# A change to a kernel

A Trainium2 kernel in Tile for eight cores. Each change is traced through the code before it is run; then its result is given, and at the end why.

## The inputs

From the reference program:

~~~python
kernel_name = 'mk_adj_preln_d1_adj_256_d006ec'
_drawn_inputs = setup_float32
def setup_float32(seed: int = 0):
    np.random.seed(seed)
    _w = jnp.asarray
    def _rec_inputs():
        import jax
        import jax.numpy as jnp
        _gk = jax.random.key(0)
        x = -0.000929 + 1 * jax.random.normal(jax.random.fold_in(_gk, 1), (8192, 256), jnp.float32)
        _a = jax.random.bernoulli(jax.random.fold_in(_gk, 2), 0.00390625, (8192, 8192))
        _a = jnp.logical_or(_a, jnp.swapaxes(_a, -1, -2))
        _a = jnp.logical_or(_a, jnp.eye(8192, dtype=bool))
        _af = _a.astype(jnp.float32)
        _af = _af * jax.random.uniform(jax.random.fold_in(_gk, 3), (8192, 8192), jnp.float32, 0.05, 1)
        adj = _af
        return x, adj
    x, adj = _rec_inputs()
    def _L0_gnn_setup():
        import jax, jax.numpy as jnp
        import numpy as np
        N = 4096
        IN = 256
        H = 8
        D = 32
        ALPHA = 0.2
        key = jax.random.key(0)
        ks = jax.random.split(key, 9)
        xav = lambda k, sh: jax.random.normal(k, sh, jnp.float32) * np.float32(np.sqrt(2.0 / (sh[0] + sh[-1])))
        return {'x': jax.random.normal(ks[0], (N, IN), jnp.float32), 'adj_matrix': jax.random.uniform(ks[1], (N, N), jnp.float32), 'W': xav(ks[2], (H * D, IN)), 'We': xav(ks[3], (H, 1)), 'be': jnp.zeros((H,), jnp.float32), 'a_src': xav(ks[4], (H, D)), 'a_dst': xav(ks[5], (H, D)), 'Wr': xav(ks[6], (H * D, IN)), 'br': jnp.zeros((H * D,), jnp.float32)}
    _L0_gnn_all = _L0_gnn_setup()
    _L0_gnn_in = {k: v for k, v in _L0_gnn_all.items() if k in ('W', 'We', 'be', 'a_src', 'a_dst', 'Wr', 'br', )}
    del _L0_gnn_all
    return {
        "x": x,
        "adj": adj,
        "L0_gnn_W": _L0_gnn_in["W"],
        "L0_gnn_We": _L0_gnn_in["We"],
        "L0_gnn_be": _L0_gnn_in["be"],
        "L0_gnn_a_src": _L0_gnn_in["a_src"],
        "L0_gnn_a_dst": _L0_gnn_in["a_dst"],
        "L0_gnn_Wr": _L0_gnn_in["Wr"],
        "L0_gnn_br": _L0_gnn_in["br"],
    }
def setup_float32(seed=0):
    import zlib
    import numpy as np
    out = dict(_drawn_inputs(seed))
    spreads = {'L0_gnn_be': (0.0, 0.8), 'L0_gnn_br': (0.0, 0.1)}
    factors = {'L0_gnn_We': 4.996, 'L0_gnn_a_src': 3.188}
    for name, (base, spread) in spreads.items():
        noise = np.random.default_rng([zlib.crc32(name.encode()), seed]).standard_normal(out[name].shape)
        drawn = base * np.exp(spread * noise) if base else spread * noise
        out[name] = jnp.asarray(drawn.astype(out[name].dtype))
    for name, factor in factors.items():
        out[name] = (out[name] * factor).astype(out[name].dtype)
    return out
def setup_inputs():
    return {k: jnp.asarray(v).astype(jnp.bfloat16) for k, v in setup_float32(0).items()}
~~~

## The kernel

This version passes the check below.

~~~python
import numpy as np
import ml_dtypes
import concourse.bass as bass
from concourse import mybir
from concourse.kernels.custom_comms.mesh import tile_mesh_allgather_device
BF = mybir.dt.bfloat16
F32 = mybir.dt.float32
U16 = mybir.dt.uint16
U32 = mybir.dt.uint32
I32 = mybir.dt.int32
A = mybir.AluOpType
AF = mybir.ActivationFunctionType
AX = mybir.AxisListType
H, D, C, NI, P = 8, 32, 256, 8, 128
NL = 12
RW = 272
TOFF = 264
KC = 2048
GROUP = [list(range(8))]
def input_shard_spec():
    s = ("core_a", "core_b", "hbm")
    return {"x": (s, None), "adj": (s, None)}
def kernel(tc, ins, outs):
    nc = tc.nc
    x, adj = ins["x"], ins["adj"]
    W, We, be = ins["L0_gnn_W"], ins["L0_gnn_We"], ins["L0_gnn_be"]
    a_src, a_dst = ins["L0_gnn_a_src"], ins["L0_gnn_a_dst"]
    Wr, br = ins["L0_gnn_Wr"], ins["L0_gnn_br"]
    out = outs[0]
    bf = ml_dtypes.bfloat16
    def rows(ap, s, r):
        return ap[s * 512:(s + 1) * 512, :].rearrange("(p r) c -> r p c", r=4)[r]
    with tc.sbuf_pool(name="const", bufs=1) as cp:
        ident = cp.tile([P, P], BF, name="ident")
        nc.sync.dma_start(ident[:], nc.inline_tensor(np.eye(P).astype(bf), name="c_ident")[:, :])
        blk = np.zeros((P, 2, H), np.float32)
        for t in range(2):
            for p in range(P):
                blk[p, t, (t * P + p) // D] = 1
        blkc = cp.tile([P, 2, H], BF, name="blkc")
        nc.scalar.dma_start(blkc[:], nc.inline_tensor(blk.astype(bf), name="c_blk")[:, :, :])
        ones1 = cp.tile([1, P], BF, name="ones1")
        nc.vector.memset(ones1[:], 1.0)
        wew = cp.tile([P, H], BF, name="wew")
        nc.sync.dma_start(wew[:], We[:, :].rearrange("h o -> o h").to_broadcast([P, H]))
        beb = cp.tile([P, H], BF, name="beb")
        nc.sync.dma_start(beb[:], be[:].unsqueeze(0).to_broadcast([P, H]))
        brr = cp.tile([1, C], BF, name="brr")
        nc.sync.dma_start(brr[:], br[:].unsqueeze(0))
        sres = cp.tile([P, NI, H], F32, name="sres")
        resid = cp.tile([P, NI, C], BF, name="resid")
        HT = cp.tile([P, 16, 4, RW], BF, name="HT")
        key = [cp.tile([P, KC], F32, name=f"key{c}") for c in range(8192 // KC)]
        for c, k in enumerate(key):
            nc.gpsimd.iota(k[:].bitcast(I32), [[1, KC]], base=c * KC, channel_multiplier=0)
        lkall = cp.tile([P, NI, 16], F32, name="lkall")
        f8all = cp.tile([P, NI, 8], F32, name="f8all")
        onesc = cp.tile([P, 1], BF, name="onesc")
        nc.vector.memset(onesc[:], 1.0)
        zero = cp.tile([P, H, 33], BF, name="zero")
        nc.vector.memset(zero[:], 0.0)
        wkey = cp.tile([P, P], F32, name="wkey")
        nc.gpsimd.iota(wkey[:].bitcast(I32), [[1, P]], base=0, channel_multiplier=0)
        def const(name, arr, dt):
            t = cp.tile(list(arr.shape), dt, name=name)
            nc.gpsimd.dma_start(t[:], nc.inline_tensor(arr, name="c_" + name)[tuple([slice(None)] * arr.ndim)])
            return t
        pi = np.arange(P)
        jrev = const("jrev", np.eye(P)[::-1].astype(bf), BF)
        selw = np.zeros((P, 8, P), np.float32)
        for e in range(8):
            for l in range(4):
                cc, g = np.arange(l * 32, l * 32 + 32), np.arange(32)
                selw[e * 4 + l, e, cc] = 1
                selw[32 + l * 8 + e, e, cc] = -(31 - 2 * g)
                selw[64 + l * 8 + e, e, cc] = -1
                selw[96, e, cc] = -(g * g // 16 * 16)
                selw[97, e, cc] = -(g * g % 16)
        selw = const("selw", selw.astype(bf), BF)
        gcol = const("gcol", (pi % 32)[:, None].astype(np.float32), F32)
        OHs = cp.tile([P, 4, 4, 8, P], BF, name="OHs")
        rq = [cp.tile([P, 4, H, P], BF, name=f"rq{k}") for k in range(2)]
        segw = const("segw", np.repeat(np.arange(1, 65, dtype=np.float32)[None], P, 0), F32)
        rowb = const("rowb", np.stack([((it // 4) * 512 + pi * 4 + it % 4) * 64.0 - 1 for it in range(NI)], 1).astype(np.float32), F32)
        shl = cp.tile([P, NI, H], BF, name="shl")
        wd = cp.tile([P, H, P], BF, name="wd")
        for h in range(H):
            nc.vector.tensor_tensor(wd[:, h, :], ident[:], wew[:, h:h + 1].to_broadcast([P, P]), A.mult)
        adjw = adj[:, :].rearrange("r (s w) -> (r s) w", w=P)
        with tc.tile_pool(name="dr", bufs=1, space=bass.MemoryType.DRAM) as dr, \
                tc.sbuf_pool(name="wa", bufs=2) as wa:
            NC = 8192 // KC
            T = [{} for _ in range(NI)]
            def hi(ap, n):
                return ap.bitcast(BF).rearrange("p (e t) -> p e t", t=2)[:, :, 1]
            def lo(ap):
                return ap.bitcast(U16).rearrange("p (e t) -> p e t", t=2)[:, :, 0]
            def a_load(it):
                T[it]["at"] = []
                for c in range(NC):
                    at = wa.tile([P, KC], BF, name="at", bufs=4)
                    nc.sync.dma_start(at[:], rows(adj, it // 4, it % 4)[:, c * KC:(c + 1) * KC])
                    T[it]["at"].append(at)
            def a_key(it, c):
                nc.gpsimd.tensor_copy(hi(key[c][:], KC), T[it]["at"][c][:])
            def a_max(it, s):
                if s == 0:
                    T[it]["cand"] = wa.tile([P, 64, 8], F32, name="cand", bufs=1)
                c, o = divmod(s * P, KC)
                nc.vector.max(T[it]["cand"][:, s, :], key[c][:, o:o + P])
            def a_win(it):
                t = T[it]
                cand = t["cand"]
                fl = wa.tile([P, 64], F32, name="fl")
                nc.vector.scalar_tensor_tensor(
                    fl[:], cand[:].bitcast(BF).rearrange("p s (e t) -> p s e t", t=2)[:, :, 7, 1], 0.0, segw[:], A.is_gt, A.mult)
                f8 = f8all[:, it, :]
                nc.vector.max(f8, fl[:])
                sg = wa.tile([P, 1], F32, name="sg")
                nc.vector.tensor_scalar(sg[:], f8all[:, it, 0:1], 1.0, None, A.max)
                wix = wa.tile([P, 1], U32, name="wix")
                nc.vector.tensor_tensor(wix[:], sg[:], rowb[:, it:it + 1], A.add)
                so = wa.tile([P, 1], F32, name="so")
                nc.vector.tensor_scalar(so[:], sg[:], 1.0, 128.0, A.subtract, A.mult)
                win = wa.tile([P, P], BF, name="win")
                nc.gpsimd.indirect_dma_start(win[:], None, adjw, bass.IndirectOffsetOnAxis(ap=wix[:], axis=0))
                t["so"], t["win"] = so, win
                t["mk"] = wa.tile([P, P], F32, name="mk")
                t["cand2"] = wa.tile([P, 520], F32, name="cand2", bufs=1)
            def a_merge(it, s):
                t = T[it]
                cs = t["cand"][:, s * 4:(s + 1) * 4, :].rearrange("p a e -> p (a e)")
                m8 = t["mk"][:, s * 8:(s + 1) * 8]
                nc.vector.max(m8, cs)
                nc.vector.match_replace(t["cand2"][:, s * 32:(s + 1) * 32], m8, cs, 0.0)
            def a_left(it):
                t = T[it]
                nc.vector.tensor_copy(hi(wkey[:], P), t["win"][:])
                w8 = wa.tile([P, 8], F32, name="w8")
                nc.vector.max(w8[:], wkey[:])
                wk2 = wa.tile([P, P], F32, name="wk2")
                nc.vector.match_replace(wk2[:], w8[:], wkey[:], 0.0)
                c2 = t["cand2"][:, 512:520]
                nc.vector.max(c2, wk2[:])
                nc.vector.tensor_scalar(lo(c2), lo(c2), t["so"][:, 0:1], None, A.add)
                nc.vector.tensor_copy(f8all[:, it, 2:3], hi(c2, 8)[:, 7:8])
                lk = lkall[:, it, :]
                nc.vector.max(lk[:, 0:8], t["cand2"][:])
                nc.vector.match_replace(t["cand2"][:], lk[:, 0:8], t["cand2"][:], 0.0)
                nc.vector.max(lk[:, 8:16], t["cand2"][:])
                t["lk"] = lk[:, 0:NL]
            with tc.sbuf_pool(name="pro", bufs=1) as pr, \
                    tc.tile_pool(name="prps", bufs=2, space=bass.MemoryType.PSUM) as pp:
                xs = pr.tile([P, NI, C], BF, name="xs")
                for it in range(NI):
                    (nc.sync, nc.scalar)[it % 2].dma_start(
                        xs[:, it, :], rows(x, it // 4, it % 4))
                wsb = pr.tile([P, 2, C], BF, name="wsb")
                nc.sync.dma_start(wsb[:], W[:, :].rearrange("(t p) c -> p t c", p=P))
                wrsb = pr.tile([P, 2, C], BF, name="wrsb")
                nc.scalar.dma_start(wrsb[:], Wr[:, :].rearrange("(t p) c -> p t c", p=P))
                acol = pr.tile([P, 2, 2], BF, name="acol")
                nc.sync.dma_start(acol[:, :, 0:1], a_dst[:, :].rearrange("(t h) d -> (h d) t", t=2).unsqueeze(2))
                nc.scalar.dma_start(acol[:, :, 1:2], a_src[:, :].rearrange("(t h) d -> (h d) t", t=2).unsqueeze(2))
                a_load(0)
                for c in range(NC):
                    if c < 2:
                        nc.scalar.activation(hi(key[c][:], KC), T[0]["at"][c][:], AF.Copy)
                    else:
                        a_key(0, c)
                rw = pr.tile([P, 2, C + 32], BF, name="rw")
                wrT = pr.tile([P, 2, C], BF, name="wrT")
                for src, dst in ((wsb, rw), (wrsb, wrT)):
                    pt = pp.tile([P, 2, C], BF, name="pt", tag="pt")
                    for ch in range(2):
                        for t in range(2):
                            nc.tensor.transpose(pt[:, ch, t * P:(t + 1) * P], src[:, t, ch * P:(ch + 1) * P], ident[:])
                    nc.vector.tensor_copy(dst[:, :, 0:C], pt[:])
                Am = pr.tile([P, 2, 2, H], BF, name="Am")
                for t in range(2):
                    for k in range(2):
                        nc.vector.tensor_tensor(Am[:, t, k, :], blkc[:, t, :],
                                                acol[:, t, k:k + 1].to_broadcast([P, H]), A.mult)
                for ch in range(2):
                    pa = pp.tile([P, 16], F32, name="pa")
                    for t in range(2):
                        nc.tensor.matmul(pa[:], wsb[:, t, ch * P:(ch + 1) * P], Am[:, t], start=t == 0, stop=t == 1)
                    nc.vector.tensor_copy(rw[:, ch, C:C + 16], pa[:])
                    nc.vector.tensor_tensor(rw[:, ch, C + 16:C + 32], pa[:], rw[:, ch, C:C + 16], A.subtract)
                st = pr.tile([P, NI, 6], F32, name="st")
                mv = pr.tile([P, NI, 2], F32, name="mv")
                rs = pr.tile([P, NI], F32, name="rs")
                nb = pr.tile([P, NI], F32, name="nb")
                for g in range(2):
                    for it in range(g * 4, g * 4 + 4):
                        nc.vector.bn_stats(st[:, it, :], xs[:, it, :])
                        nc.vector.bn_aggr(mv[:, it, :], st[:, it, :])
                    gs = slice(g * 4, g * 4 + 4)
                    nc.vector.tensor_scalar(rs[:, gs], mv[:, gs, 1], 1e-5, None, A.add)
                    nc.scalar.activation(rs[:, gs], rs[:, gs], AF.Sqrt)
                    nc.vector.reciprocal(rs[:, gs], rs[:, gs])
                    nc.vector.scalar_tensor_tensor(nb[:, gs], mv[:, gs, 0], -1.0, rs[:, gs], A.mult, A.mult)
                mine = pr.tile([P, NI, RW], BF, name="mine")
                h0T = pr.tile([P, 2, NI, P], BF, name="h0T")
                nc.vector.memset(mine[:, :, 0:264].rearrange("p i (h e) -> p i h e", h=H)[:, :, :, D:D + 1], 1.0)
                for it in range(NI):
                    h0 = pr.tile([P, C], BF, name="h0", bufs=3)
                    nc.scalar.activation(h0[:], xs[:, it, :], AF.Relu, bias=nb[:, it:it + 1], scale=rs[:, it:it + 1])
                    pt = pp.tile([P, 2, P], BF, name="ph", tag="pt")
                    for ch in range(2):
                        nc.tensor.transpose(pt[:, ch, :], h0[:, ch * P:(ch + 1) * P], ident[:])
                    nc.vector.tensor_copy(h0T[:, :, it, :], pt[:])
                    ph = pp.tile([P, C + 32], F32, name="phh")
                    for ch in range(2):
                        nc.tensor.matmul(ph[:], h0T[:, ch, it, :], rw[:, ch, :], start=ch == 0, stop=ch == 1)
                    nc.scalar.activation(mine[:, it, 0:264].rearrange("p (h e) -> p h e", h=H)[:, :, 0:D],
                                         ph[:, 0:C].rearrange("p (h d) -> p h d", h=H), AF.Copy)
                    sv = pr.tile([P, 16], F32, name="sv", bufs=2)
                    nc.vector.tensor_copy(sv[:], ph[:, C + 16:C + 32])
                    nc.vector.tensor_tensor(sv[:], sv[:], ph[:, C:C + 16], A.add)
                    nc.vector.tensor_copy(mine[:, it, TOFF:TOFF + H], sv[:, 0:8])
                    nc.vector.tensor_tensor(sres[:, it, :], sv[:, 8:16], beb[:], A.add)
                    if it % 4 == 3:
                        g = it // 4
                        tile_mesh_allgather_device(
                            tc, HT[:].rearrange("p (R s) r c -> s p R (r c)", R=8)[g],
                            mine[:, g * 4:g * 4 + 4, :].rearrange("p i c -> p (i c)"), "R p f -> S p R f", replica_groups=GROUP)
                        if g == 0:
                            nc.gpsimd.memset(rq[0][96:P].rearrange("p q h n -> p (q h n)").bitcast(I32), 0x3F803F80)
                for it in range(NI):
                    pq = pp.tile([P, C], F32, name="pq", tag="pa")
                    for ch in range(2):
                        nc.tensor.matmul(pq[:], h0T[:, ch, it, :], wrT[:, ch, :], start=ch == 0, stop=False)
                    nc.tensor.matmul(pq[:], ident[:], xs[:, it, :], start=False, stop=False)
                    nc.tensor.matmul(pq[:], ones1[:], brr[:], start=False, stop=True)
                    nc.scalar.activation(resid[:, it, :], pq[:], AF.Copy)
            nc.gpsimd.memset(OHs[:].rearrange("p l q e n -> p (l q e n)").bitcast(F32), 0.0)
            nc.gpsimd.memset(rq[1][96:P].rearrange("p q h n -> p (q h n)").bitcast(I32), 0x3F803F80)
            nc.vector.tensor_copy(shl[:], sres[:])
            tab = dr.tile([8192, RW], BF, name="tab")
            for s in range(64):
                a_max(0, s)
            a_load(1)
            for c in range(NC):
                nc.scalar.activation(hi(key[c][:], KC), T[1]["at"][c][:], AF.Copy)
            for s in (0, 2, 4, 6, 8, 10, 12, 14, 1, 3, 5, 7, 9, 11, 13, 15):
                nc.scalar.dma_start(tab[s * 512:(s + 1) * 512, :].rearrange("(p r) c -> p r c", r=4), HT[:, s])
            psx = tc.tile_pool(name="ps", bufs=1, space=bass.MemoryType.PSUM)
            ps = psx.__enter__()
            wkx = tc.sbuf_pool(name="wk", bufs=2, reuse_waits="tile")
            wk = wkx.__enter__()
            def b_bits(it):
                t = T[it]
                mlo = lo(t["mk"][:])
                t1 = wk.tile([P, P], U16, name="t1")
                t2 = wk.tile([P, P], U16, name="t2")
                t3 = wk.tile([P, P], U16, name="t3")
                tg = wk.tile([P, 2, 4, 4, 8], BF, name="tg")
                nc.vector.tensor_scalar(t1[:], mlo, 5, 12, A.logical_shift_right, A.bitwise_and)
                nc.vector.tensor_scalar(t2[:], mlo, 3, None, A.bitwise_and)
                nc.vector.tensor_scalar(t3[:], mlo, 2, 31, A.logical_shift_right, A.bitwise_and)
                nc.vector.tensor_tensor(t1[:], t1[:], t2[:], A.add)
                nc.vector.tensor_copy(tg[:, 0].rearrange("p q l e -> p q e l"), t1[:].rearrange("p (q e l) -> p q e l", q=4, l=4))
                nc.vector.tensor_copy(tg[:, 1].rearrange("p q l e -> p q e l"), t3[:].rearrange("p (q e l) -> p q e l", q=4, l=4))
                t["tg"] = tg
                t["mb"] = wk.tile([P, P], BF, name="mb")
                nc.vector.tensor_scalar(t["mb"][:], hi(t["mk"][:], P), 0.0, -1e30, A.is_le, A.mult)
            def b_lix(it):
                t = T[it]
                t["lix"] = wk.tile([P, NL], U32, name="lix")
                nc.vector.tensor_copy(t["lix"][:], lo(t["lk"]))
                t["lmb"] = wk.tile([P, NL], F32, name="lmb")
                nc.vector.tensor_scalar(t["lmb"][:], hi(t["lk"], NL), 0.0, -1e30, A.is_le, A.mult)
            def b_tr(it):
                pg = ps.tile([P, 2, P], F32, name="pg", tag=f"po{(it + 1) % 2}", bufs=1)
                for k, m_ in ((0, jrev), (1, ident)):
                    nc.tensor.matmul(pg[:, k, :], T[it]["tg"][:, k].rearrange("p q l e -> p (q l e)"), m_[:],
                                     start=True, stop=True, skip_group_check=True)
                T[it]["pg"] = pg
            def b_pack(it):
                t = T[it]
                pg = t["pg"]
                pk = wk.tile([P, 32], F32, name="pk")
                pku = wk.tile([P, 32], U16, name="pku")
                pv = pg[:, 0, :].rearrange("p (e n) -> p e n", n=4)
                gT = wk.tile([P, 2, P], BF, name="gT")
                nc.vector.tensor_copy(gT[:, 0, :], pg[:, 1, :])
                nc.vector.scalar_tensor_tensor(gT[:, 1, :], gT[:, 0, :], -31.0, gT[:, 0, :], A.add, A.mult)
                nc.vector.tensor_scalar(pk[:], pv[:, :, 3], 16.0, None, A.mult)
                nc.vector.tensor_tensor(pk[:], pk[:], pv[:, :, 2], A.add)
                nc.vector.scalar_tensor_tensor(pk[:], pk[:], 16.0, pv[:, :, 1], A.mult, A.add)
                nc.vector.scalar_tensor_tensor(pku[:], pk[:], 16.0, pv[:, :, 0], A.mult, A.add)
                tgd = dr.tile([P, 32], U16, name="tgd", bufs=2)
                gd = dr.tile([2, P, P], BF, name="gd", bufs=2)
                nc.sync.dma_start(gd[:, :, :].rearrange("k p n -> p k n"), gT[:])
                nc.sync.dma_start(tgd[:, :], pku[:])
                t["tgd"], t["gd"] = tgd, gd
            def b_bcast(it):
                t = T[it]
                tagB = wk.tile([P, 4, 8, 32], U16, name="tagB", bufs=3)
                gB = wk.tile([P, 4, 8, P], BF, name="gB", bufs=1)
                for l in range(4):
                    nc.sync.dma_start(gB[l * 32:(l + 1) * 32], t["gd"][0].rearrange("(q l e) n -> l q (e n)", l=4, e=8)[l].unsqueeze(0).to_broadcast([32, 4, 8 * P]))
                for l in range(4):
                    nc.sync.dma_start(tagB[l * 32:(l + 1) * 32], t["tgd"][:, :].rearrange("(q l e) n -> l q (e n)", l=4, e=8)[l].unsqueeze(0).to_broadcast([32, 4, 256]))
                t["tagB"], t["gB"] = tagB, gB
            def b_rq(it):
                t = T[it]
                rqt = rq[it % 2]
                for k in range(2):
                    for q in range(4):
                        nc.sync.dma_start(rqt[32 + 32 * k:64 + 32 * k, q], t["gd"][k, q * 32:(q + 1) * 32, :].unsqueeze(1).to_broadcast([32, H, P]))
            def b_px(it):
                t = T[it]
                t["y"] = wk.tile([P, 128 + NL, H], F32, name="y", bufs=1)
                t["px"] = [ps.tile([P, 64, H], F32, name=f"px{b}", tag=f"px{b}", bufs=1) for b in range(2)]
            def b_px2(it, b, k):
                t = T[it]
                mhi = hi(t["mk"][:], P)
                px = t["px"][b]
                if k == 0:
                    nc.tensor.matmul(px[:], ident[:], t["mb"][:, b * 64:(b + 1) * 64].unsqueeze(2).to_broadcast([P, 64, H]),
                                     start=True, stop=False)
                elif k <= 1:
                    nc.tensor.matmul(px[:], ident[:], shl[:, it, :].unsqueeze(1).to_broadcast([P, 64, H]),
                                     start=False, stop=False)
                else:
                    for h in range((k - 2) * 4, (k - 1) * 4):
                        nc.tensor.matmul(px[:, :, h], wd[:, h, :], mhi[:, b * 64:(b + 1) * 64], start=False, stop=False)
            def b_oh(it):
                t = T[it]
                gf = t["gB"][:].rearrange("p q e n -> p (q e n)")
                nc.vector.tensor_scalar(gf, gf, gcol[:, 0:1], None, A.is_equal)
                for l in range(4):
                    nc.sync.dma_start(OHs[l * 32:(l + 1) * 32, l], t["gB"][l * 32:(l + 1) * 32])
            def b_t(it, q, k):
                t = T[it]
                for e in range(k, k + 1):
                    sr = q * 8 + e
                    for l in range(4):
                        sl = sr * 4 + l
                        nc.tensor.matmul_sparse(t["px"][sl // 64][:, sl % 64, :], OHs[:, l, q, e, :], t["tagB"][:, q, e, :],
                                                HT[:, sr // 2, :, TOFF:TOFF + H], start=False, stop=sl % 64 == 63)
            def b_left(it):
                t = T[it]
                G = wk.tile([P, NL, RW], BF, name="G", bufs=1)
                for k in range(NL):
                    nc.gpsimd.indirect_dma_start(G[:, k, :], None, tab[:, :], bass.IndirectOffsetOnAxis(ap=t["lix"][:, k:k + 1], axis=0))
                t["G"] = G
            def b_xl(it):
                t = T[it]
                G = t["G"]
                xl = wk.tile([P, NL, H], F32, name="xl")
                lhi = hi(t["lk"], NL)
                nc.gpsimd.tensor_tensor(xl[:], lhi.unsqueeze(2).to_broadcast([P, NL, H]), wew[:].unsqueeze(1).to_broadcast([P, NL, H]), A.mult)
                nc.gpsimd.tensor_tensor(xl[:], xl[:], sres[:, it, :].unsqueeze(1).to_broadcast([P, NL, H]), A.add)
                nc.gpsimd.tensor_tensor(xl[:], xl[:], t["lmb"][:].unsqueeze(2).to_broadcast([P, NL, H]), A.add)
                nc.gpsimd.tensor_tensor(xl[:], xl[:], G[:, :, TOFF:TOFF + H], A.add)
                t["xl"] = xl
            def b_yl(it):
                t = T[it]
                nc.vector.scalar_tensor_tensor(t["y"][:, 128:128 + NL, :], t["xl"][:], 0.2, t["xl"][:], A.mult, A.max)
            def b_relu(it, b):
                t = T[it]
                nc.scalar.activation(t["y"][:, b * 64:(b + 1) * 64, :], t["px"][b][:], AF.Relu, scale=0.8)
            def b_y(it, b):
                t = T[it]
                yy = t["y"][:, b * 64:(b + 1) * 64, :]
                nc.vector.scalar_tensor_tensor(yy, t["px"][b][:], 0.2, yy, A.mult, A.add)
            def b_m(it):
                t = T[it]
                t["m"] = wk.tile([P, H], F32, name="m")
                nc.vector.tensor_reduce(t["m"][:], t["y"][:].rearrange("p s h -> p h s"), AX.X, A.max)
            def b_z(it):
                t = T[it]
                t["z"] = wk.tile([P, 128 + NL, H], BF, name="z", bufs=1)
                nc.vector.tensor_tensor(t["z"][:], t["y"][:], t["m"][:].unsqueeze(1).to_broadcast([P, 128 + NL, H]), A.subtract)
            def b_exp(it):
                t = T[it]
                t["pr"] = wk.tile([P, 128 + NL, H], BF, name="pr", bufs=1)
                nc.scalar.activation(t["pr"][:], t["z"][:], AF.Exp)
            def b_pT(it):
                t = T[it]
                t["ptp"] = ps.tile([P, H, P], BF, name="ptp", tag=f"po{it % 2}", bufs=1)
                for h in range(H):
                    nc.tensor.transpose(t["ptp"][:, h, :], t["pr"][:, 0:128, h], ident[:])
            def b_pTc(it):
                t = T[it]
                pT = wk.tile([P, H, P], BF, name="pT", bufs=1)
                nc.vector.tensor_copy(pT[:], t["ptp"][:])
                for q in range(4):
                    nc.sync.dma_start(rq[it % 2][0:32, q], pT[q * 32:(q + 1) * 32])
            def b_gp(it):
                t = T[it]
                t["GP"] = wk.tile([P, NL, H, 33], BF, name="GP", bufs=1)
                nc.gpsimd.tensor_tensor(t["GP"][:], t["G"][:, :, 0:264].rearrange("p k (h e) -> p k h e", h=H),
                                        t["pr"][:, 128:128 + NL, :].unsqueeze(3).to_broadcast([P, NL, H, 33]), A.mult)
            def c_start(it):
                t = T[it]
                t["po"] = ps.tile([P, H, 33], F32, name="po", tag=f"po{it % 2}", bufs=1)
                nc.tensor.matmul(t["po"][:], ident[:], zero[:], start=True, stop=False)
            def c_left(it, k):
                nc.tensor.matmul(T[it]["po"][:], ident[:], T[it]["GP"][:, k], start=False, stop=False)
            def c_sel(it, sr):
                t = T[it]
                q, e = divmod(sr, 8)
                pw = ps.tile([P, 2, 4, P], F32, name="pw", bufs=2)
                for hg in range(2):
                    nc.tensor.matmul(pw[:, hg], selw[:, e, :], rq[it % 2][:, q, hg * 4:hg * 4 + 4, :], start=True, stop=True)
                t["pw", sr] = pw
            def c_act(it, sr):
                t = T[it]
                t["wt", sr] = wk.tile([P, H, P], BF, name="wt", bufs=3)
                nc.scalar.activation(t["wt", sr][:], t["pw", sr][:].rearrange("p a h n -> p (a h) n"), AF.Relu)
            def c_mm(it, sr):
                t = T[it]
                q, e = divmod(sr, 8)
                for h in range(H):
                    nc.tensor.matmul_sparse(t["po"][:, h, :], t["wt", sr][:, h, :], t["tagB"][:, q, e, :],
                                            HT[:, sr // 2, :, h * 33:h * 33 + 33], start=False,
                                            stop=sr == 31 and h == H - 1)
            def d_fin(it):
                t = T[it]
                po = t["po"]
                rec = wk.tile([P, H], F32, name="rec")
                nc.vector.reciprocal(rec[:], po[:, :, D])
                o1 = wk.tile([P, H, D], F32, name="o1", bufs=1)
                nc.vector.tensor_tensor(o1[:], po[:, :, 0:D], rec[:].unsqueeze(2).to_broadcast([P, H, D]), A.mult)
                res = wk.tile([P, C], BF, name="res")
                nc.vector.tensor_tensor(res[:], o1[:].rearrange("p h d -> p (h d)"), resid[:, it, :], A.add)
                t["res"] = res
            def d_out(it):
                every = wk.tile([P, 8, C], BF, name="every", bufs=1)
                tile_mesh_allgather_device(tc, every[:], T[it]["res"][:], "R p f -> S p R f", replica_groups=GROUP)
                T[it]["every"] = every
            def d_store(it):
                nc.sync.dma_start(out[:, :].rearrange("(R s p r) c -> s r p R c", R=8, s=2, r=4)[it // 4, it % 4], T[it]["every"][:])
            flagi = cp.tile([1, NI + 1], I32, name="flagi")
            def f_flag():
                fa = wk.tile([P, NI, 3], F32, name="fa", bufs=1)
                nc.vector.tensor_copy(fa[:, :, 0], lkall[:].bitcast(BF).rearrange("p i (e t) -> p i e t", t=2)[:, :, NL, 1])
                nc.vector.tensor_copy(fa[:, :, 1:3], f8all[:, :, 1:3])
                fm = wk.tile([P, NI], F32, name="fm", bufs=1)
                nc.vector.tensor_reduce(fm[:], fa[:], AX.X, A.max)
                fb = wk.tile([P, NI], BF, name="fb", bufs=1)
                nc.vector.tensor_scalar(fb[:], fm[:], 0.0, None, A.is_gt)
                fev = wk.tile([P, 8, NI], BF, name="fev", bufs=1)
                tile_mesh_allgather_device(tc, fev[:], fb[:], "R p f -> S p R f", replica_groups=GROUP)
                T[0]["fev"] = fev
            def f_sum():
                pf = ps.tile([1, 64], F32, name="pf", tag="px1", bufs=1)
                nc.tensor.matmul(pf[:], onesc[:], T[0]["fev"][:].rearrange("p r f -> p (r f)"), start=True, stop=True)
                fs = wk.tile([1, NI + 1], F32, name="fs", bufs=1)
                nc.vector.tensor_reduce(fs[:, 0:NI], pf[:].rearrange("p (r i) -> p i r", r=8), AX.X, A.max)
                nc.vector.tensor_reduce(fs[:, NI:NI + 1], fs[:, 0:NI], AX.X, A.max)
                nc.vector.tensor_copy(flagi[:], fs[:])
            ET = mybir.EngineType
            with tc.manual_schedule(engines={ET.PE, ET.DVE, ET.Activation, ET.SP, ET.Pool}):
                ev = {}
                def at_(u, f, *a):
                    ev.setdefault(int(u), []).append((f, a))
                for m in range(NI):
                    A0, B0, D0 = 64 * (m - 2) - (7 if m > 1 else 0), 64 * (m - 1), 64 * (m + 1)
                    if m > 1:
                        at_(max(A0 - 62, -155 + m), a_load, m)
                        for c in range(NC):
                            at_(max(A0 + (-36, -35, -22, -5)[c], -150), a_key, m, c)
                    for s in range(64 if m else 0):
                        at_(A0 - 14 + s * 0.57, a_max, m, s)
                    at_(A0 + 23, a_win, m)
                    for s in range(16):
                        at_(A0 + 24 + s * 0.64, a_merge, m, s)
                    at_(A0 + 35, b_bits, m)
                    at_(B0 - 20 if m > 1 else A0 + 36, a_left, m)
                    at_(B0 - 19 if m > 1 else A0 + 37, b_lix, m)
                    at_(A0 + 39, b_tr, m)
                    at_(A0 + 41, b_pack, m)
                    at_(B0 - (0 if m else 26), b_left, m)
                    at_(B0 - (24 if m > 1 else 18), b_bcast, m)
                    at_(B0 - (11.5 if m > 1 else 10) if m else B0 + 20, b_oh, m)
                    at_(B0 - (4 if m else 20), b_px, m)
                    for b in range(2):
                        for k in range(4):
                            at_(B0 - (4 if m else 20) + (b * 4 + k) * 0.8, b_px2, m, b, k)
                    at_(B0 + (1 if m else -17), b_rq, m)
                    for q in range(4):
                        for k in range(8):
                            at_(B0 + 2 + (8 * q + k) * 0.9 if m else B0 + 21 + (8 * q + k) * 0.35, b_t, m, q, k)
                    S0 = B0 - (5 if m else 0)
                    at_(S0 + 33 if m else S0 + 24, b_xl, m)
                    at_(S0 + 37, b_yl, m)
                    at_(S0 + 38, b_relu, m, 0)
                    at_(S0 + 39, b_relu, m, 1)
                    at_(S0 + 41, b_y, m, 0)
                    at_(S0 + 42, b_y, m, 1)
                    at_(S0 + 43, b_m, m)
                    at_(S0 + 44, b_z, m)
                    at_(S0 + 51, b_exp, m)
                    at_(S0 + 52, b_gp, m)
                    at_(S0 + 54, b_pT, m)
                    at_(S0 + 56, b_pTc, m)
                    at_(D0 + 3, d_fin, m)
                    at_(D0 + 17, d_out, m)
                    at_(D0 + 31, d_store, m)
                at_(64 * 6 + 18, f_flag)
                at_(64 * 6 + 45, f_sum)
                for U in range(-160, 64 * (NI + 1) + 2):
                    n, u = divmod(U, 64)
                    k, odd = divmod(U, 2)
                    if not odd and 0 <= k < 32 * NI:
                        if k == 0:
                            c_sel(0, 0)
                        if k % 32 == 0:
                            c_start(k // 32)
                        c_act(*divmod(k, 32))
                    if not odd and 0 <= k <= 32 * NI:
                        if k + 1 < 32 * NI:
                            c_sel(*divmod(k + 1, 32))
                        if k:
                            c_mm(*divmod(k - 1, 32))
                    for f, a in ev.get(U, []):
                        f(*a)
                    if 0 <= n < NI:
                        if 30 <= u < 30 + NL:
                            c_left(n, u - 30)
            wkx.__exit__(None, None, None)
            psx.__exit__(None, None, None)
        flag = nc.values_load(flagi[0:1, NI:NI + 1], min_val=0, max_val=4096)
        with tc.If(flag > 0):
            with tc.sbuf_pool(name="dn", bufs=1) as dp:
                sel = dp.tile([H, H, P], BF, name="sel")
                nc.gpsimd.dma_start(sel[:], nc.inline_tensor(
                    np.repeat(np.eye(H)[:, :, None], P, 2).astype(bf), name="c_sel")[:, :, :])
                with tc.tile_pool(name="dps", bufs=2, space=bass.MemoryType.PSUM) as dq:
                    def dT(s):
                        return rq[s // 8][0:H].rearrange("p q h n -> p (q h n)")[:, (s % 8) * 512:(s % 8 + 1) * 512].rearrange("p (r g) -> p r g", r=4)
                    at = OHs[:, 0:2].rearrange("p l q e n -> p (l q e n)").rearrange("p (s r g) -> p s r g", s=16, r=4)
                    pm = OHs[:, 2:4].rearrange("p l q e n -> p (l q e n)").rearrange("p (s r g) -> p s r g", s=16, r=4)
                    for s in range(16):
                        pt = dq.tile([H, 4, P], BF, name="pt")
                        for r in range(4):
                            nc.tensor.transpose(pt[:, r, :], HT[:, s, r, TOFF:TOFF + H], ident[:])
                        nc.vector.tensor_copy(dT(s), pt[:])
                    for it in range(NI):
                        ft = nc.values_load(flagi[0:1, it:it + 1], min_val=0, max_val=4096)
                        with tc.If(ft > 0):
                            atr = dp.tile([P, 8192], BF, name="atr")
                            nc.sync.dma_start(atr[:], rows(adj, it // 4, it % 4))
                            nc.vector.tensor_copy(at.rearrange("p s r g -> p s g r"),
                                                  atr[:].rearrange("p (s g r) -> p s g r", s=16, r=4))
                            dmb = dp.tile([P, 16, 4, P], BF, name="dmb", tag="atr")
                            nc.vector.tensor_scalar(dmb[:], at, 0.0, -1e30, A.is_le, A.mult)
                            dpo = dq.tile([P, H, D + 1], F32, name="dpo")
                            for h in range(H):
                                dm4 = dp.tile([P, 4], F32, name="dm4", bufs=2)
                                for s in range(16):
                                    dx = dq.tile([P, 4, P], F32, name="dx")
                                    nc.tensor.matmul(dx[:], ident[:], dmb[:, s], start=True, stop=False)
                                    nc.tensor.matmul(dx[:], sel[:, h, :], dT(s), start=False, stop=False)
                                    nc.tensor.matmul(dx[:], wd[:, h, :], at[:, s], start=False, stop=True)
                                    dy = key[s // 4][:, (s % 4) * 512:(s % 4 + 1) * 512].rearrange("p (r g) -> p r g", r=4)
                                    nc.scalar.activation(dy, dx[:], AF.Identity, bias=sres[:, it, h:h + 1])
                                    nc.vector.scalar_tensor_tensor(dy, dy, 0.2, dy, A.mult, A.max)
                                dm = dp.tile([P, 1], F32, name="dm", bufs=2)
                                for c in range(4):
                                    nc.vector.tensor_reduce(dm4[:, c:c + 1], key[c][:], AX.X, A.max)
                                nc.vector.tensor_reduce(dm[:], dm4[:], AX.X, A.max)
                                nc.vector.tensor_scalar(dm[:], dm[:], -1.0, None, A.mult)
                                for c in range(4):
                                    nc.scalar.activation(pm[:, c * 4:(c + 1) * 4].rearrange("p s r g -> p (s r g)"), key[c][:], AF.Exp, bias=dm[:, 0:1])
                                for s in range(16):
                                    ptt = dq.tile([P, 4, P], BF, name="ptt", tag="pt")
                                    for r in range(4):
                                        nc.tensor.transpose(ptt[:, r, :], pm[:, s, r, :], ident[:])
                                    dpT = dp.tile([P, 4, P], BF, name="dpT", bufs=3)
                                    nc.vector.tensor_copy(dpT[:], ptt[:])
                                    for r in range(4):
                                        nc.tensor.matmul(dpo[:, h, :], dpT[:, r, :], HT[:, s, r, h * 33:h * 33 + 33],
                                                         start=(s == 0 and r == 0 and h == 0), stop=(s == 15 and r == 3),
                                                         skip_group_check=True)
                            dres = dp.tile([P, C], BF, name="dres")
                            drec = dp.tile([P, H], F32, name="drec", bufs=2)
                            nc.vector.reciprocal(drec[:], dpo[:, :, D])
                            dt1 = dp.tile([P, H, D], F32, name="dt1", bufs=2)
                            nc.vector.tensor_tensor(dt1[:], dpo[:, :, 0:D], drec[:].unsqueeze(2).to_broadcast([P, H, D]), A.mult)
                            nc.vector.tensor_tensor(dres[:], dt1[:].rearrange("p h d -> p (h d)"), resid[:, it, :], A.add)
                            dev = dp.tile([P, 8, C], BF, name="dev", bufs=2)
                            tile_mesh_allgather_device(tc, dev[:], dres[:], "R p f -> S p R f", replica_groups=GROUP)
                            nc.sync.dma_start(out[:, :].rearrange("(R s p r) c -> s r p R c", R=8, s=2, r=4)[it // 4, it % 4], dev[:])
~~~

## The check

Each version is built for the chip and then run in the instruction-level simulator with its race detector on. The run must end, and the outputs must be finite and agree with the reference within bounds. A version can fail by a data race, a semaphore race, a deadlock, NaN or inf, wrong values, a read of memory that it has not written, or a refusal by the build. The simulator fills memory that was never written with NaN and refuses most reads of bytes that still belong to an earlier tile. Tile gives a tile its slot at its first write; tiles of one tag take their slots in the order in which the code first writes them, while other ready work may be reordered; a deadlock over slots is found when the kernel is built.

## Change 1, to the kernel above

~~~diff
--- before.py
+++ after.py
@@ -13,6 +13,9 @@
 AX = mybir.AxisListType
 H, D, C, NI, P = 8, 32, 256, 8, 128
 NL = 12
+GRP_T = [(0, 1), (2, 3), (4, 5), (6,), (7,)]
+GRP = [0, 0, 1, 1, 2, 2, 3, 4]
+FG = 2
 RW = 272
 TOFF = 264
 KC = 2048
@@ -377,7 +380,7 @@
                 nc.vector.tensor_tensor(t["z"][:], t["y"][:], t["m"][:].unsqueeze(1).to_broadcast([P, 128 + NL, H]), A.subtract)
             def b_exp(it):
                 t = T[it]
-                t["pr"] = wk.tile([P, 128 + NL, H], BF, name="pr", bufs=1)
+                t["pr"] = t["z"]
                 nc.scalar.activation(t["pr"][:], t["z"][:], AF.Exp)
             def b_pT(it):
                 t = T[it]
@@ -426,15 +429,21 @@
                 nc.vector.reciprocal(rec[:], po[:, :, D])
                 o1 = wk.tile([P, H, D], F32, name="o1", bufs=1)
                 nc.vector.tensor_tensor(o1[:], po[:, :, 0:D], rec[:].unsqueeze(2).to_broadcast([P, H, D]), A.mult)
-                res = wk.tile([P, C], BF, name="res")
-                nc.vector.tensor_tensor(res[:], o1[:].rearrange("p h d -> p (h d)"), resid[:, it, :], A.add)
-                t["res"] = res
-            def d_out(it):
-                every = wk.tile([P, 8, C], BF, name="every", bufs=1)
-                tile_mesh_allgather_device(tc, every[:], T[it]["res"][:], "R p f -> S p R f", replica_groups=GROUP)
-                T[it]["every"] = every
-            def d_store(it):
-                nc.sync.dma_start(out[:, :].rearrange("(R s p r) c -> s r p R c", R=8, s=2, r=4)[it // 4, it % 4], T[it]["every"][:])
+                g = GRP[it]
+                if it == GRP_T[g][0]:
+                    T[it]["res"] = wk.tile([P, len(GRP_T[g]) * C + (NI if g == FG else 0)], BF, name="res", tag="res", bufs=1 if len(GRP_T[g]) > 1 else 1)
+                res = T[GRP_T[g][0]]["res"]
+                o = (it - GRP_T[g][0]) * C
+                nc.vector.tensor_tensor(res[:, o:o + C], o1[:].rearrange("p h d -> p (h d)"), resid[:, it, :], A.add)
+            def d_out(g):
+                res = T[GRP_T[g][0]]["res"]
+                every = wk.tile([P, 8, res.shape[1]], BF, name="every", tag="every", bufs=1)
+                tile_mesh_allgather_device(tc, every[:], res[:], "R p f -> S p R f", replica_groups=GROUP)
+                T[GRP_T[g][0]]["every"] = every
+            def d_store(g):
+                for k, it in enumerate(GRP_T[g]):
+                    nc.sync.dma_start(out[:, :].rearrange("(R s p r) c -> s r p R c", R=8, s=2, r=4)[it // 4, it % 4],
+                                      T[GRP_T[g][0]]["every"][:, :, k * C:(k + 1) * C])
             flagi = cp.tile([1, NI + 1], I32, name="flagi")
             def f_flag():
                 fa = wk.tile([P, NI, 3], F32, name="fa", bufs=1)
@@ -442,16 +451,13 @@
                 nc.vector.tensor_copy(fa[:, :, 1:3], f8all[:, :, 1:3])
                 fm = wk.tile([P, NI], F32, name="fm", bufs=1)
                 nc.vector.tensor_reduce(fm[:], fa[:], AX.X, A.max)
-                fb = wk.tile([P, NI], BF, name="fb", bufs=1)
-                nc.vector.tensor_scalar(fb[:], fm[:], 0.0, None, A.is_gt)
-                fev = wk.tile([P, 8, NI], BF, name="fev", bufs=1)
-                tile_mesh_allgather_device(tc, fev[:], fb[:], "R p f -> S p R f", replica_groups=GROUP)
-                T[0]["fev"] = fev
+                o = len(GRP_T[FG]) * C
+                nc.vector.tensor_scalar(T[GRP_T[FG][0]]["res"][:, o:o + NI], fm[:], 0.0, None, A.is_gt)
             def f_sum():
-                pf = ps.tile([1, 64], F32, name="pf", tag="px1", bufs=1)
-                nc.tensor.matmul(pf[:], onesc[:], T[0]["fev"][:].rearrange("p r f -> p (r f)"), start=True, stop=True)
+                pf = ps.tile([1, 8, NI], F32, name="pf", tag="px1", bufs=1)
+                nc.tensor.matmul(pf[:], onesc[:], T[GRP_T[FG][0]]["every"][:, :, len(GRP_T[FG]) * C:], start=True, stop=True)
                 fs = wk.tile([1, NI + 1], F32, name="fs", bufs=1)
-                nc.vector.tensor_reduce(fs[:, 0:NI], pf[:].rearrange("p (r i) -> p i r", r=8), AX.X, A.max)
+                nc.vector.tensor_reduce(fs[:, 0:NI], pf[:].rearrange("p r i -> p i r"), AX.X, A.max)
                 nc.vector.tensor_reduce(fs[:, NI:NI + 1], fs[:, 0:NI], AX.X, A.max)
                 nc.vector.tensor_copy(flagi[:], fs[:])
             ET = mybir.EngineType
@@ -464,7 +470,7 @@
                     if m > 1:
                         at_(max(A0 - 62, -155 + m), a_load, m)
                         for c in range(NC):
-                            at_(max(A0 + (-36, -35, -22, -5)[c], -150), a_key, m, c)
+                            at_(max(A0 + (-36, -29, -22, -5)[c], -150), a_key, m, c)
                     for s in range(64 if m else 0):
                         at_(A0 - 14 + s * 0.57, a_max, m, s)
                     at_(A0 + 23, a_win, m)
@@ -487,8 +493,8 @@
                         for k in range(8):
                             at_(B0 + 2 + (8 * q + k) * 0.9 if m else B0 + 21 + (8 * q + k) * 0.35, b_t, m, q, k)
                     S0 = B0 - (5 if m else 0)
-                    at_(S0 + 33 if m else S0 + 24, b_xl, m)
-                    at_(S0 + 37, b_yl, m)
+                    at_(S0 + 27 if m else S0 + 24, b_xl, m)
+                    at_(S0 + (36 if m else 37), b_yl, m)
                     at_(S0 + 38, b_relu, m, 0)
                     at_(S0 + 39, b_relu, m, 1)
                     at_(S0 + 41, b_y, m, 0)
@@ -500,10 +506,11 @@
                     at_(S0 + 54, b_pT, m)
                     at_(S0 + 56, b_pTc, m)
                     at_(D0 + 3, d_fin, m)
-                    at_(D0 + 17, d_out, m)
-                    at_(D0 + 31, d_store, m)
-                at_(64 * 6 + 18, f_flag)
-                at_(64 * 6 + 45, f_sum)
+                    if m == GRP_T[GRP[m]][-1]:
+                        at_(D0 + 17, d_out, GRP[m])
+                        at_(D0 + 31, d_store, GRP[m])
+                at_(64 * 6 + 5, f_flag)
+                at_(64 * 6 + 34, f_sum)
                 for U in range(-160, 64 * (NI + 1) + 2):
                     n, u = divmod(U, 64)
                     k, odd = divmod(U, 2)
~~~

### Trace

1. The diff, in order.
 - Constants: `GRP_T`, `GRP`, `FG` map eight row tiles to five groups, with the flags riding in group 2.
 - `b_exp`: `t["pr"] = t["z"]`; tag `pr` disappears and Exp runs in place.
 - `d_fin`: tag `res`, one slot, up to 2*256+8 = 520 columns; each row tile writes its 256 columns.
 - `d_out`/`d_store`: one gather per group into tag `every`, one slot, up to [P, 8, 520].
 - `f_flag`: writes columns 512:520 of group 2's `res`; `fb`, `fev` and their gather go.
 - `f_sum`: `pf` becomes [1, 8, 8], still tag `px1`, reading `every[:, :, 512:]`.
 - Times: `a_key` c=1 from -35 to -29; `b_xl` from S0+33 to S0+27; `b_yl` to S0+36 (both for m>0); `d_out`/`d_store` on the last member only; `f_flag` from 402 to 389; `f_sum` from 429 to 418.

2. Space. The constants add up to about 128880 bytes per partition (HT 34816, keys 32768, OHs 32768, rq 16384, resid 4096 and smaller ones). `wa` takes 23840 (`at` 16384, `cand2` 2080, `cand` 2048, the rest small). `wk` took about 56480 before. That is about 209200. The change adds 4224 for `every` (8320 against 4096) and 32 for `res` (1056 padded against 1024), and removes 2240 for `pr`, 128 for `fev` and 32 for `fb`: +1856. About 211056 results, against about 208 KiB by the Trainium skill's SBUF page. It fits by about 1.7 KiB; any scratch inside the gather helper is left out of the printed lines.

3. Exp in place. Does an earlier reader of `z` lose data? `b_z(m)` writes at S0+44, Exp reads and writes the same elements at S0+51, `b_gp` and `b_pT` read at S0+52 and S0+54, and `b_z(m+1)` comes at S0+108. Input and output patterns are identical and of one dtype, so each element is replaced by its own result. The single `z` slot now waits for `b_gp(m)` and the transposes, both written earlier than `b_z(m+1)`. No cycle forms here.

4. Groups, first trip. `d_fin(0)` at 67 allocates `res` [P,512] and writes 0:256; `d_fin(1)` at 131 writes 256:512; `d_out(0)` at 128+17 = 145 reads both; `d_store(0)` at 159 stores two slices. `d_fin(2)` at 195 takes the slot after that gather's read. Each of the 512 columns has a writer.

5. Middle trip, group 2. `d_fin(4)` at 323, `d_fin(5)` at 387, `f_flag` at 389 writes 512:520, `d_out(2)` at 401, `d_store(2)` at 415. Are the flags' inputs ready at 389? The last `a_left` is m=7 at B0-20 = 364, which fills `lkall` and `f8all[:, 7, 2:3]`; `a_win(7)` at 336 fills the rest. All 520 columns are written before the gather reads them.

6. Last trip. `d_fin(6)` at 451 and `d_out(3)` at 465 reuse the slots after 401, 415 and 418. `d_fin(7)` at 515, `d_out(4)` at 529 and `d_store(4)` at 543 lie below the loop's end of 578. All eight row tiles are stored.

7. The moved Pool and VectorE work. `a_key(m,1)` at A0-29 comes after `a_max(m-1)` has read key 1 (through about A0-60) and before `a_max(m,16)` at about A0-5. `a_load` of the next tile is still after it. `b_xl` at B0+22 follows `b_left` at B0 and reads `G`, `lmb`, `lk` and `sres`, all with earlier writers. `b_yl` at B0+31 reads `xl` after that and makes the first write of `y`; readers of the previous `y` ended a trip earlier. These moves hold.

8. `f_sum` at 64*6+34 = 418. Operands: `every[:, :, 512:]` is [P, 8, 8] BF in SBUF, `onesc` [P,1], output [1, 8, 8] F32, 256 bytes in a bank. The reduce view `p r i -> p i r` yields the same eight maxima. Shapes are legal and the gather was issued at 401.

9. Is the `px1` slot free for `pf`? The tag has `bufs=1` and its previous tile is `px[1]` of m=7. For m=7, B0 = 64*6 = 384 and S0 = 384-5 = 379. The last `b_t` falls at int(384+2+27.9) = 413. `at_(S0 + 39, b_relu, m, 1)` gives 418, and `at_(S0 + 42, b_y, m, 1)` gives 421. `b_y` reads it: `nc.vector.scalar_tensor_tensor(yy, t["px"][b][:], 0.2, yy, A.mult, A.add)`. At 418 `b_relu(7,1)` is appended first and `f_sum` after it, but `b_y(7,1)` is still three units away. Before the change `f_sum` stood at 429, after 421.

10. Following the waits. `pf`'s first write is the TensorE matmul in `f_sum`. It needs the slot of `px[1]`, which is released only after every accessor, `b_y(7,1)` on VectorE included. The same `f_sum` puts `nc.vector.tensor_reduce(fs[:, 0:NI], pf[:]...)` on VectorE at 418, ahead of `b_y(7,1)` at 421. That reduce waits for the matmul. The Trainium skill's PSUM page makes the VectorE queue strict FIFO, so `b_y` cannot pass the reduce once they are queued in this order.

11. Can the scheduler move `b_y` ahead? The loop is inside `tc.manual_schedule(engines={ET.PE, ET.DVE, ...})`, which names both engines, and the whole time table only has meaning if the written order is the queue order. Its body is left out. With that order the cycle is: matmul of `pf` -> `b_y(7,1)` -> reduce of `pf` -> matmul of `pf`. A second bank could break it, but `tag="px1", bufs=1` gives none.

12. Weighing. Grouping, aliasing and space close on printed lines. The slot cycle of step 10 does not depend on run-time timing: it is fixed by 418 < 421 and one slot. A deadlock over slots should be found when the kernel is built, before any value is computed. The doubt left is whether the manual schedule keeps VectorE in written order. The forecast is a deadlock over tag `px1`.

Verdict before the run: it deadlocks (chance of passing: 8 in 100).

### Result

The version deadlocked.

~~~text
concourse.bass_interp.DeadlockException: Deadlock detected!
Tile pf_6588 (needed by I-6589, InstMatmult from kernel.py::458) is waiting for a slot of tag 'px1' of pool 'ps' (bufs=1); all of that tag's slots are held by px1_6113.
If the tiles on a line above must be live at the same time, raise bufs= for their tag or give some of them another tag.
Core 0, ins I-6591, InstTensorReduce from kernel.py::460 deadlocked waiting for instruction I-6589, InstMatmult from kernel.py::458 to complete in instruction I-6591
Core 0, ins I-6592, InstTensorReduce from kernel.py::461 deadlocked waiting for instruction I-6591, InstTensorReduce from kernel.py::460 to complete in instruction I-6592
Core 0, ins I-6593, InstTensorCopy from kernel.py::462 deadlocked waiting for instruction I-6592, InstTensorReduce from kernel.py::461 to complete in instruction I-6593
Core 0, ins I-6593, InstTensorCopy from kernel.py::462 deadlocked waiting for instruction I-6591, InstTensorReduce from kernel.py::460 to complete in instruction I-6593
Core 0, ins I-6594, InstMatmult from kernel.py::406 deadlocked waiting for instruction I-6589, InstMatmult from kernel.py::458 to start in instruction I-6594
Core 0, ins I-6595, InstMatmult from kernel.py::406 deadlocked waiting for instruction I-6594, InstMatmult from kernel.py::406 to start in instruction I-6595
Core 0, ins I-6599, InstMatmult from kernel.py::412 deadlocked waiting for instruction I-6595, InstMatmult from kernel.py::406 to start in instruction I-6599
Core 0, ins I-6600, InstMatmult from kernel.py::412 deadlocked waiting for instruction I-6599, InstMatmult from kernel.py::412 to start in instruction I-6600
Core 0, ins I-6601, InstMatmultSparse from kernel.py::422 deadlocked waiting for instruction I-6600, InstMatmult from kernel.py::412 to start in instruction I-6601
Core 0, ins I-6601, InstMatmultSparse from kernel.py::422 deadlocked waiting fo
~~~

## Trying a fix

Steps 9 and 10 found it: `pf_6588`, written by matmul I-6589, waits for `px1_6113`, whose last reader `b_y(7,1)` at 421 stands behind reduce I-6591 from unit 418. `f_sum` must follow that read; 422 is the earliest later unit.

~~~diff
--- before.py
+++ after.py
@@ -511,5 +511,5 @@
                         at_(D0 + 31, d_store, GRP[m])
                 at_(64 * 6 + 5, f_flag)
-                at_(64 * 6 + 34, f_sum)
+                at_(64 * 6 + 38, f_sum)
                 for U in range(-160, 64 * (NI + 1) + 2):
                     n, u = divmod(U, 64)
~~~

At 422 `b_y(7,1)` is already written on VectorE, so the `px1` slot frees without needing the `pf` reduce. `every` of group 2 is read well before `d_out(3)` at 465, and no later tile takes `px1`. Space and counts stay as they were. The remaining risk is a fault that the deadlock hid, in the wider gather or in the single `res` slot; both have their readers written before each reuse. Chance of passing: 86 in 100.

The patched version passed the check.

The run confirms that `f_sum` at 422 frees the slot, and that grouping, the in-place Exp and the space hold in the simulator; the patched version was not run on a chip. The patch cures the fault and gives up four of the eleven units by which the change had moved `f_sum`. The unit 421 was not tried. Its event list would also place `b_y(7, 1)` before `f_sum`, because `f_sum` is added later.

## Why change 1 failed

Two rules decide the case. A slot is free for the next tile of its tag only when the last accessor of the tile in it is done, which is how Tile hands out slots. The other is that VectorE, which `manual_schedule` names, kept the written order here. The body of that call is not printed, and the printed part of the message does not reach `b_y(7,1)`. The two runs show the order all the same: every other use of `px1_6113` is written before `f_sum`, and moving `f_sum` behind `b_y(7,1)` alone ended the deadlock. Before the change, 429 > 421 protected the one slot of `px1`.

On a chip. The build stops while the instructions are being ordered, so no program exists and nothing reaches a chip.

The trace in hindsight. Steps 9 and 10 decided it: 418 against 421, one slot, and the VectorE reduce written ahead of `b_y`.

Step 3 is false for the first trip: "`b_z(m+1)` comes at S0+108" holds for m>0, but for m=0 it is S0+103 (39 against S0 = -64). The order that the step needs is the same. Step 7's "through about A0-60" is about A0-53 for m=2, since A0 goes from -64 to -7; `a_key` at A0-29 is still later.

Step 11 rested on the unprinted body of `manual_schedule`; the result settles that no reordering rescued `b_y`. The pass of the patched version settles the space doubt of step 2, and the in-place Exp and the grouping, for the simulator. No second fault showed.

To carry over. When a call is moved earlier in a manually scheduled time table, find, for every tag it allocates from, the earlier tile whose slot the new tile takes, and compare the call's time with that tile's last accessor. With one slot that is the tag's previous tile. If an instruction that waits for the new tile stands ahead of that accessor on the same in-order engine, or ahead of something that the accessor itself waits for, the slot can never be freed.
